# A change to a kernel

A Trainium2 kernel in Tile. Each change is traced through the code before it is run; then its result is given, and at the end why.

## The inputs

From the reference program:

~~~python
kernel_name = 'mk_adaln_attn_ffn_d1_seqx_r8_8ddb86'
~~~

The reference program's inputs, by name, type and shape:

~~~text
x: float32 [4, 256, 256]
fside_BxSxS_0: float32 [4, 256, 256]
cond_512: float32 [4, 64]
L0_cond_w: float32 [256]
L0_cond_u: float32 [256]
L0_attn_W_in: float32 [256, 256]
L0_attn_b_in: float32 [256]
L0_attn_W_gate: float32 [256, 256]
L0_attn_b_gate: float32 [256]
L0_attn_forget_lambda: float32 [256]
L0_cond2_w: float32 [256]
L0_cond2_u: float32 [256]
L0_ffn_w_router: float32 [8, 256]
L0_ffn_wg: float32 [8, 640, 256]
L0_ffn_wu: float32 [8, 640, 256]
L0_ffn_wd: float32 [8, 256, 640]
L0_ffn_sg: float32 [2, 640, 256]
L0_ffn_su: float32 [2, 640, 256]
L0_ffn_sd: float32 [2, 256, 640]
~~~

## The kernel

This version passes the check below.

~~~python
from contextlib import ExitStack
import concourse.bass as bass
import concourse.tile as tile
from concourse import mybir
from concourse.masks import make_identity
from concourse._compat import with_exitstack
F32 = mybir.dt.float32
AF = mybir.ActivationFunctionType
ALU = mybir.AluOpType
AX = mybir.AxisListType
PSUM = bass.MemoryType.PSUM
P = 128
B, T, C, TD = 4, 256, 256, 64
NT = B * T
NC = C // P
TH = 512
NH = NT // TH
BH = TH // T
E, I, NSH = 8, 640, 2
NI = I // P
NTT = NT // P
GU = 2 * NC * I
EXP_MIN = -88.0
W1, U1, B_IN, B_GATE, LAM, W2, U2 = range(7)
@with_exitstack
def adaln_attn_ffn(ctx: ExitStack, tc, xT, sideT, cond, par, wio, wr, wgu, wd, outT):
    nc = tc.nc
    const = ctx.enter_context(tc.tile_pool(name="const", bufs=1))
    keep = ctx.enter_context(tc.tile_pool(name="keep", bufs=1))
    front = ctx.enter_context(tc.tile_pool(name="front", bufs=1))
    small = ctx.enter_context(tc.tile_pool(name="small", bufs=1))
    wpool = ctx.enter_context(tc.tile_pool(name="weights", bufs=3))
    ffn = ctx.enter_context(tc.tile_pool(name="ffn", bufs=3))
    ps_gu = ctx.enter_context(tc.tile_pool(name="ps_gu", bufs=2, space=PSUM))
    ps_acc = ctx.enter_context(tc.tile_pool(name="ps_acc", bufs=1, space=PSUM))
    par_sb = const.tile([P, 7, NC], F32, name="par_sb")
    nc.sync.dma_start(par_sb, par)
    cond_sb = const.tile([P, B, TD], F32, name="cond_sb")
    nc.scalar.dma_start(cond_sb, cond.partition_broadcast(P))
    side = [keep.tile([P, NC, TH], F32, name=f"side{h}") for h in range(NH)]
    xs = [keep.tile([P, NC, TH], F32, name=f"x{h}") for h in range(NH)]
    wio_sb = const.tile([P, 2, NC, C], F32, name="wio_sb")
    wr_sb = const.tile([P, NC, E], F32, name="wr_sb")
    nc.sync.dma_start(side[0], sideT[:, :, 0:TH])
    nc.scalar.dma_start(xs[0], xT[:, :, 0:TH])
    nc.sync.dma_start(wio_sb, wio)
    nc.scalar.dma_start(wr_sb, wr)
    for h in range(1, NH):
        nc.sync.dma_start(side[h], sideT[:, :, bass.ts(h, TH)])
        nc.scalar.dma_start(xs[h], xT[:, :, bass.ts(h, TH)])
    def load_expert(s):
        gu = wpool.tile([P, 2, NC, I], F32, tag="gu", name=f"gu{s}")
        nc.sync.dma_start(gu, wgu[s])
        dn = wpool.tile([P, NI, C], F32, tag="dn", name=f"dn{s}")
        nc.sync.dma_start(dn, wd[s])
        return gu, dn
    ident = const.tile([P, P], F32, name="ident")
    make_identity(nc, ident)
    eps = const.tile([P, 1], F32, name="eps")
    nc.gpsimd.memset(eps, 1e-6)
    earlier = const.tile([P, 1, E, E], F32, name="earlier")
    nc.gpsimd.memset(earlier, 0.0)
    for e in range(1, E):
        nc.gpsimd.memset(earlier[:, :, e, 0:e], 1.0)
    def pcol(j):
        return par_sb[:, j, :]
    def tiny(name, n=NC):
        return small.tile([P, n], F32, name=name)
    tf = tiny("tf", B)
    nc.vector.tensor_reduce(tf, cond_sb, AX.X, ALU.add)
    nc.vector.tensor_scalar(tf, tf, EXP_MIN, None, ALU.max)
    nc.scalar.activation(tf, tf, AF.Exp, scale=-1.0)
    nc.vector.tensor_scalar(tf, tf, 1.0, None, ALU.add)
    nc.vector.reciprocal(tf, tf)
    half_tf = tiny("half_tf", B)
    nc.vector.tensor_scalar(half_tf, tf, 0.5, 0.5, ALU.mult, ALU.add)
    out_tf = const.tile([P, B], F32, name="out_tf")
    nc.vector.tensor_scalar(out_tf, tf, 0.2, 0.8, ALU.mult, ALU.add)
    decays = []
    for n, j in ((1, W1), (2, W2)):
        ew = tiny(f"ew{n}")
        nc.scalar.activation(ew, pcol(j), AF.Exp)
        nc.scalar.activation(ew, ew, AF.Exp, scale=-1.0)
        dec = const.tile([P, NC, B], F32, name=f"decay{n}")
        for c in range(NC):
            nc.vector.tensor_scalar(dec[:, c, :], half_tf, ew[:, c : c + 1], None, ALU.mult)
        decays.append(dec)
    lam = pcol(LAM)
    y = tiny("y")
    nc.vector.tensor_scalar(y, lam, -1.0, None, ALU.mult)
    nc.vector.tensor_tensor(y, y, lam, ALU.min)
    nc.scalar.activation(y, y, AF.Exp)
    s = tiny("s")
    nc.vector.tensor_scalar(s, y, 2.0, None, ALU.add)
    nc.vector.reciprocal(s, s)
    nc.vector.tensor_tensor(s, s, y, ALU.mult)
    s2 = tiny("s2")
    nc.vector.tensor_tensor(s2, s, s, ALU.mult)
    ser = tiny("ser")
    nc.vector.tensor_scalar(ser, s2, 1.0 / 17.0, None, ALU.mult)
    for k in (15, 13, 11, 9, 7, 5, 3):
        nc.vector.scalar_tensor_tensor(ser, ser, 1.0 / k, s2, ALU.add, ALU.mult)
    nc.vector.scalar_tensor_tensor(ser, ser, 1.0, s, ALU.add, ALU.mult)
    relu = tiny("relu")
    nc.vector.tensor_scalar(relu, lam, 0.0, None, ALU.max)
    sp = tiny("sp")
    nc.vector.scalar_tensor_tensor(sp, ser, 2.0, relu, ALU.mult, ALU.add)
    sp8 = const.tile([P, NC], F32, name="sp8")
    nc.vector.tensor_scalar(sp8, sp, -8.0, None, ALU.mult)
    sp4 = const.tile([P, NC], F32, name="sp4")
    nc.vector.tensor_scalar(sp4, sp, -4.0, None, ALU.mult)
    def exps(h):
        ek = front.tile([P, NC, TH], F32, tag="ek", name=f"ek{h}", bufs=2)
        nc.vector.tensor_scalar(ek, side[h], 30.0, None, ALU.min)
        nc.scalar.activation(ek, ek, AF.Exp)
        ekv = front.tile([P, NC, TH], F32, tag="ekv", name=f"ekv{h}", bufs=2)
        nc.gpsimd.tensor_tensor(ekv, ek, side[h], ALU.mult)
        ds = []
        for n, j in ((1, U1), (2, U2)):
            d = front.tile([P, NC, TH], F32, tag=f"d{n}", name=f"d{n}_{h}", bufs=2)
            for c in range(NC):
                nc.vector.tensor_scalar(
                    d[:, c, :], side[h][:, c, :], par_sb[:, j, c : c + 1], 30.0, ALU.add, ALU.min
                )
            nc.scalar.activation(d, d, AF.Exp)
            nc.gpsimd.tensor_tensor(d, d, ek, ALU.subtract)
            dv = front.tile([P, NC, TH], F32, tag=f"dv{n}", name=f"dv{n}_{h}", bufs=2)
            nc.gpsimd.tensor_tensor(dv, d, side[h], ALU.mult)
            ds.append((d, dv))
        return [(ek, ekv, *d) for d in ds]
    def quotient(h, n, ek, ekv, d, dv):
        sums = []
        for name, src, own in (("num", ekv, dv), ("den", ek, d)):
            f = front.tile([P, NC, TH], F32, tag="f" + name, name=f"f{name}{n}_{h}")
            r = front.tile([P, NC, TH], F32, tag="r" + name, name=f"r{name}{n}_{h}")
            for c in range(NC):
                for b in range(BH):
                    bb = h * BH + b
                    a = decays[n - 1][:, c, bb : bb + 1].to_broadcast([P, T])
                    cut = slice(b * T, (b + 1) * T)
                    fwd = src[:, c, cut]
                    nc.vector.tensor_tensor_scan(f[:, c, cut], a, fwd, 0.0, ALU.mult, ALU.add)
                    nc.vector.tensor_tensor_scan(
                        r[:, c, cut][:, ::-1], a, fwd[:, ::-1], 0.0, ALU.mult, ALU.add
                    )
            nc.vector.tensor_tensor(f, f, r, ALU.add)
            nc.vector.tensor_tensor(f, f, own, ALU.add)
            sums.append(f)
        num, den = sums
        nc.vector.tensor_scalar(den, den, 1e-8, None, ALU.max)
        nc.vector.reciprocal(den, den)
        q = front.tile([P, NC, TH], F32, tag=f"q{n}", name=f"q{n}_{h}")
        for b in range(BH):
            bb = h * BH + b
            cut = slice(b * T, (b + 1) * T)
            nc.vector.scalar_tensor_tensor(
                q[:, :, cut], num[:, :, cut], out_tf[:, bb : bb + 1], den[:, :, cut], ALU.mult, ALU.mult
            )
        return q
    def wkv_out(out, r, q, tag):
        sg = front.tile([P, NC, TH], F32, tag="sgr", name=f"sgr{tag}")
        nc.scalar.activation(sg, r, AF.Sigmoid)
        nc.gpsimd.tensor_tensor(out, sg, q, ALU.mult)
    x2 = [keep.tile([P, NC, TH], F32, name=f"x2_{h}") for h in range(NH)]
    xt = [keep.tile([P, NC, TH], F32, name=f"xt_{h}") for h in range(NH)]
    def recurrence(h, q):
        xc = front.tile([P, NC, TH], F32, tag="xc", name=f"xc{h}")
        wkv_out(xc, xs[h], q, f"a{h}")
        gate = front.tile([P, NC, TH], F32, tag="gate", name=f"gate{h}")
        xb = front.tile([P, NC, TH], F32, tag="xb", name=f"xb{h}")
        for which, dst, bias in ((1, gate, B_GATE), (0, xb, B_IN)):
            for m in range(NC):
                pg = ps_gu.tile([P, TH], F32, tag=("pu", "pg")[which], name=f"pio{which}_{h}_{m}")
                for k in range(NC):
                    nc.tensor.matmul(
                        pg, wio_sb[:, which, k, bass.ts(m, P)], xc[:, k, :],
                        start=(k == 0), stop=(k == NC - 1),
                    )
                nc.scalar.activation(dst[:, m, :], pg, AF.Sigmoid, bias=par_sb[:, bias, m : m + 1])
        nc.gpsimd.tensor_tensor(xb, xb, xc, ALU.mult)
        al = front.tile([P, NC, TH], F32, tag="al", name=f"al{h}")
        be = gate
        for m in range(NC):
            nc.scalar.activation(al[:, m, :], gate[:, m, :], AF.Exp, scale=sp8[:, m : m + 1])
        for m in range(NC):
            nc.scalar.activation(be[:, m, :], gate[:, m, :], AF.Tanh, scale=sp4[:, m : m + 1])
        for _ in range(2):
            nc.vector.scalar_tensor_tensor(be, al, 1.0, be, ALU.add, ALU.mult)
        nc.scalar.activation(be, be, AF.Sqrt, bias=eps, scale=-1.0)
        nc.vector.tensor_tensor(xb, xb, be, ALU.mult)
        hs = front.tile([P, NC, TH], F32, tag="sgr", name=f"hs{h}")
        for c in range(NC):
            for b in range(BH):
                cut = slice(b * T, (b + 1) * T)
                nc.vector.tensor_tensor_scan(
                    hs[:, c, cut], al[:, c, cut], xb[:, c, cut], 0.0, ALU.mult, ALU.add
                )
        nc.vector.tensor_tensor(x2[h], xs[h], hs, ALU.add)
    def route():
        pl = ps_gu.tile([P, NTT, E], F32, tag="pg", name="plogits")
        for t in range(NTT):
            h, at = divmod(t * P, TH)
            for k in range(NC):
                nc.tensor.matmul(
                    pl[:, t, :], xt[h][:, k, at : at + P], wr_sb[:, k, :], start=(k == 0), stop=(k == NC - 1)
                )
        sc = small.tile([P, NTT, E], F32, name="scores")
        nc.vector.tensor_scalar(sc, pl, EXP_MIN, None, ALU.max)
        nc.scalar.activation(sc, sc, AF.Exp, scale=-1.0)
        nc.vector.tensor_scalar(sc, sc, 1.0, None, ALU.add)
        nc.vector.reciprocal(sc, sc)
        full = [P, NTT, E, E]
        other = sc.unsqueeze(2).to_broadcast(full)
        mine = sc.unsqueeze(3).to_broadcast(full)
        gt = small.tile(full, F32, name="gt")
        eq = small.tile(full, F32, name="eq")
        nc.vector.tensor_tensor(gt, other, mine, ALU.is_gt)
        nc.vector.tensor_tensor(eq, other, mine, ALU.is_equal)
        nc.vector.tensor_tensor(eq, eq, earlier.to_broadcast(full), ALU.mult)
        nc.vector.tensor_tensor(gt, gt, eq, ALU.add)
        rank = small.tile([P, NTT, E], F32, name="rank")
        nc.vector.tensor_reduce(rank, gt, AX.X, ALU.add)
        comb = small.tile([P, NTT, E], F32, name="comb")
        nc.vector.scalar_tensor_tensor(comb, rank, 1.5, sc, ALU.is_lt, ALU.mult)
        total = small.tile([P, NTT, 1], F32, name="total")
        nc.vector.tensor_reduce(total, comb, AX.X, ALU.add)
        nc.vector.reciprocal(total, total)
        nc.vector.tensor_tensor(comb, comb, total.to_broadcast([P, NTT, E]), ALU.mult)
        return comb
    def spread(comb, e):
        cb = ffn.tile([P, NT], F32, tag="cb", name=f"cb{e}", bufs=2)
        for h in range(NH):
            pt = ps_gu.tile([P, TH], F32, tag=("pg", "pu")[h % 2], name=f"pcb{e}_{h}")
            for j in range(TH // P):
                t = h * (TH // P) + j
                nc.tensor.transpose(
                    pt[:, bass.ts(j, P)], comb[:, t, e : e + 1].to_broadcast([P, P]), ident
                )
            nc.scalar.copy(cb[:, bass.ts(h, TH)], pt)
        return cb
    acc = [
        [ps_acc.tile([P, TH], F32, tag=f"acc{h}_{m}", name=f"acc{h}_{m}") for m in range(NC)]
        for h in range(NH)
    ]
    first, last = (0, 0), (NSH + E - 1, NI - 1)
    def gate_up(s, h, i):
        gu = experts[s][0]
        name = f"{s}_{h}_{i}"
        pg = ps_gu.tile([P, TH], F32, tag="pg", name=f"pg{name}")
        pu = ps_gu.tile([P, TH], F32, tag="pu", name=f"pu{name}")
        for g, ps in ((0, pg), (1, pu)):
            for k in range(NC):
                nc.tensor.matmul(
                    ps, gu[:, g, k, bass.ts(i, P)], xt[h][:, k, :], start=(k == 0), stop=(k == NC - 1)
                )
        sg = ffn.tile([P, TH], F32, tag="sg", name=f"sg{name}")
        nc.scalar.activation(sg, pg, AF.Sigmoid)
        if s >= NSH:
            nc.gpsimd.tensor_tensor(sg, sg, combs[s][:, bass.ts(h, TH)], ALU.mult)
        act = ffn.tile([P, TH], F32, tag="act", name=f"act{name}")
        nc.vector.tensor_tensor(act, pg, sg, ALU.mult)
        nc.vector.tensor_tensor(act, pu, act, ALU.mult)
        return act
    def down(unit, act):
        s, h, i = unit
        for m in range(NC):
            nc.tensor.matmul(
                acc[h][m], experts[s][1][:, i, bass.ts(m, P)], act,
                start=((s, i) == first), stop=((s, i) == last),
            )
        if (s, i) == last:
            for m in range(NC):
                o = ffn.tile([P, TH], F32, tag="out", name=f"out{h}_{m}", bufs=2)
                nc.vector.tensor_tensor(o, acc[h][m], x2[h][:, m, :], ALU.add)
                nc.sync.dma_start(outT[:, m, bass.ts(h, TH)], o)
    pending = []
    def run(s, h):
        for i in range(NI):
            unit = s, h, i
            act = gate_up(*unit)
            if pending:
                down(*pending.pop())
            pending.append((unit, act))
    experts = {s: load_expert(s) for s in range(NSH)}
    combs = {}
    first_wkv, second_wkv = {}, {}
    def begin(h):
        first_wkv[h], second_wkv[h] = exps(h)
    def middle(h):
        recurrence(h, quotient(h, 1, *first_wkv[h]))
    def end(h):
        wkv_out(xt[h], x2[h], quotient(h, 2, *second_wkv[h]), f"b{h}")
    begin(0)
    middle(0)
    end(0)
    begin(1)
    run(0, 0)
    middle(1)
    run(1, 0)
    end(1)
    run(0, 1)
    comb = route()
    run(1, 1)
    for s in range(NSH, NSH + E):
        experts[s] = load_expert(s)
        combs[s] = spread(comb, s - NSH)
        for h in range(NH):
            run(s, h)
    down(*pending.pop())
def kernel(**inputs):
    import numpy as np
    import concourse.bacc as bacc
    from concourse.bass_utils import run_bass_kernel_spmd
    a = {k: np.asarray(v) for k, v in inputs.items()}
    def channels(v):
        return v.transpose(2, 0, 1).reshape(NC, P, NT).transpose(1, 0, 2)
    def contracted(w):
        *lead, m, k = w.shape
        w = np.moveaxis(w.reshape(*lead, m, k // P, P), -1, len(lead))
        return np.moveaxis(w, -1, -2)
    names = ["L0_cond_w", "L0_cond_u", "L0_attn_b_in", "L0_attn_b_gate", "L0_attn_forget_lambda", "L0_cond2_w", "L0_cond2_u"]
    arrays = {
        "xT": channels(a["x"]),
        "sideT": channels(a["fside_BxSxS_0"]),
        "cond": a["cond_512"],
        "par": np.stack([a[n].reshape(NC, P).T for n in names], axis=1),
        "wio": np.stack([contracted(a["L0_attn_W_in"]), contracted(a["L0_attn_W_gate"])], axis=1),
        "wr": contracted(a["L0_ffn_w_router"]),
        "wgu": np.stack(
            [
                contracted(np.concatenate([a["L0_ffn_sg"], a["L0_ffn_wg"]])),
                contracted(np.concatenate([a["L0_ffn_su"], a["L0_ffn_wu"]])),
            ],
            axis=2,
        ),
        "wd": contracted(np.concatenate([a["L0_ffn_sd"], a["L0_ffn_wd"]])),
    }
    arrays = {f"in_{k}": np.ascontiguousarray(v) for k, v in arrays.items()}
    nc = bacc.Bacc("TRN2", target_bir_lowering=False, num_devices=1)
    args = [
        nc.dram_tensor(n, v.shape, mybir.dt.from_np(v.dtype), kind="ExternalInput").ap()
        for n, v in arrays.items()
    ]
    out = nc.dram_tensor("outT", (P, NC, NT), F32, kind="ExternalOutput").ap()
    with tile.TileContext(nc) as tc:
        adaln_attn_ffn(tc, *args, out)
    r = run_bass_kernel_spmd(nc, [arrays], core_ids=[0])
    got = r.results[0]["outT"]
    return np.ascontiguousarray(got.transpose(1, 0, 2).reshape(C, B, T).transpose(1, 2, 0))
~~~

## The check

Each version is built for the chip and then run in the instruction-level simulator with its race detector on. The run must end, and the outputs must be finite and agree with the reference within bounds. A version can fail by a data race, a semaphore race, a deadlock, NaN or inf, wrong values, a read of memory that it has not written, or a refusal by the build. The simulator fills memory that was never written with NaN and refuses most reads of bytes that still belong to an earlier tile. Tile gives a tile its slot at its first write; tiles of one tag take their slots in the order in which the code first writes them, while other ready work may be reordered; a deadlock over slots is found when the kernel is built.

## Change 1, to the kernel above

~~~diff
--- before.py
+++ after.py
@@ -5,55 +5,71 @@
 from concourse.masks import make_identity
 from concourse._compat import with_exitstack
 F32 = mybir.dt.float32
+I32 = mybir.dt.int32
+U32 = mybir.dt.uint32
 AF = mybir.ActivationFunctionType
 ALU = mybir.AluOpType
 AX = mybir.AxisListType
 PSUM = bass.MemoryType.PSUM
+DRAM = bass.MemoryType.DRAM
+PE = mybir.EngineType.PE
 P = 128
 B, T, C, TD = 4, 256, 256, 64
 NT = B * T
 NC = C // P
-TH = 512
-NH = NT // TH
-BH = TH // T
+TB = T // P
 E, I, NSH = 8, 640, 2
 NI = I // P
 NTT = NT // P
 GU = 2 * NC * I
+WX = GU + NI * C
+NS = 2 * NTT + E - 1
+COMB, TOK = C, C + E
+ROW = C + 16
 EXP_MIN = -88.0
 W1, U1, B_IN, B_GATE, LAM, W2, U2 = range(7)
 @with_exitstack
-def adaln_attn_ffn(ctx: ExitStack, tc, xT, sideT, cond, par, wio, wr, wgu, wd, outT):
+def adaln_attn_ffn(ctx: ExitStack, tc, xT, sideT, cond, par, wio, wr, wall, out):
     nc = tc.nc
     const = ctx.enter_context(tc.tile_pool(name="const", bufs=1))
-    keep = ctx.enter_context(tc.tile_pool(name="keep", bufs=1))
-    front = ctx.enter_context(tc.tile_pool(name="front", bufs=1))
+    dram = ctx.enter_context(tc.tile_pool(name="dram", bufs=1, space=DRAM))
     small = ctx.enter_context(tc.tile_pool(name="small", bufs=1))
-    wpool = ctx.enter_context(tc.tile_pool(name="weights", bufs=3))
-    ffn = ctx.enter_context(tc.tile_pool(name="ffn", bufs=3))
-    ps_gu = ctx.enter_context(tc.tile_pool(name="ps_gu", bufs=2, space=PSUM))
-    ps_acc = ctx.enter_context(tc.tile_pool(name="ps_acc", bufs=1, space=PSUM))
+    ps_gu = ctx.enter_context(tc.tile_pool(name="ps_gu", bufs=4, space=PSUM))
+    ps_acc = ctx.enter_context(tc.tile_pool(name="ps_acc", bufs=2, space=PSUM))
+    ps_one = ctx.enter_context(tc.tile_pool(name="ps_one", bufs=2, space=PSUM))
+    early = ctx.enter_context(ExitStack())
+    load = early.enter_context(tc.tile_pool(name="load", bufs=2))
+    keep = early.enter_context(tc.tile_pool(name="keep", bufs=2))
     par_sb = const.tile([P, 7, NC], F32, name="par_sb")
     nc.sync.dma_start(par_sb, par)
     cond_sb = const.tile([P, B, TD], F32, name="cond_sb")
     nc.scalar.dma_start(cond_sb, cond.partition_broadcast(P))
-    side = [keep.tile([P, NC, TH], F32, name=f"side{h}") for h in range(NH)]
-    xs = [keep.tile([P, NC, TH], F32, name=f"x{h}") for h in range(NH)]
     wio_sb = const.tile([P, 2, NC, C], F32, name="wio_sb")
     wr_sb = const.tile([P, NC, E], F32, name="wr_sb")
-    nc.sync.dma_start(side[0], sideT[:, :, 0:TH])
-    nc.scalar.dma_start(xs[0], xT[:, :, 0:TH])
+    side, xs = {}, {}
+    def load_batch(b):
+        side[b] = load.tile([P, NC, T], F32, tag="side", name=f"side{b}")
+        nc.sync.dma_start(side[b], sideT[:, :, bass.ts(b, T)])
+        xs[b] = load.tile([P, NC, T], F32, tag="x", name=f"x{b}")
+        nc.scalar.dma_start(xs[b], xT[:, :, bass.ts(b, T)])
+    load_batch(0)
     nc.sync.dma_start(wio_sb, wio)
+    load_batch(1)
     nc.scalar.dma_start(wr_sb, wr)
-    for h in range(1, NH):
-        nc.sync.dma_start(side[h], sideT[:, :, bass.ts(h, TH)])
-        nc.scalar.dma_start(xs[h], xT[:, :, bass.ts(h, TH)])
-    def load_expert(s):
-        gu = wpool.tile([P, 2, NC, I], F32, tag="gu", name=f"gu{s}")
-        nc.sync.dma_start(gu, wgu[s])
-        dn = wpool.tile([P, NI, C], F32, tag="dn", name=f"dn{s}")
-        nc.sync.dma_start(dn, wd[s])
-        return gu, dn
+    shared = [const.tile([P, WX], F32, name=f"shared{s}") for s in range(NSH)]
+    for s in range(NSH):
+        nc.sync.dma_start(shared[s], wall[s])
+    experts = const.tile([P, E * WX], F32, name="experts")
+    def load_experts(first, last):
+        for e in range(first, last):
+            nc.sync.dma_start(experts[:, bass.ts(e, WX)], wall[NSH + e])
+    FRONT = 3
+    work = [
+        experts[:, (E - FRONT) * WX + k * NC * T : (E - FRONT) * WX + (k + 1) * NC * T].rearrange(
+            "p (c t) -> p c t", c=NC
+        )
+        for k in range(FRONT * WX // (NC * T))
+    ]
     ident = const.tile([P, P], F32, name="ident")
     make_identity(nc, ident)
     eps = const.tile([P, 1], F32, name="eps")
@@ -62,6 +78,26 @@
     nc.gpsimd.memset(earlier, 0.0)
     for e in range(1, E):
         nc.gpsimd.memset(earlier[:, :, e, 0:e], 1.0)
+    ones = const.tile([P, P], F32, name="ones")
+    nc.gpsimd.memset(ones, 1.0)
+    before = const.tile([P, P], F32, name="before")
+    nc.gpsimd.memset(before, 1.0)
+    nc.gpsimd.affine_select(
+        out=before, in_=before, pattern=[[1, P]], compare_op=ALU.is_gt, fill=0.0, base=0, channel_multiplier=-1
+    )
+    steps = const.tile([P, 1, NTT], F32, name="steps")
+    nc.gpsimd.iota(steps, [[0, 1], [P, NTT]], base=0, channel_multiplier=0, allow_small_or_imprecise_dtypes=True)
+    slots = const.tile([P, NS, 1], F32, name="slots")
+    nc.gpsimd.iota(slots, [[1, NS], [0, 1]], base=0, channel_multiplier=0, allow_small_or_imprecise_dtypes=True)
+    numbers = const.tile([P, 1, E], F32, name="numbers")
+    nc.gpsimd.iota(numbers, [[0, 1], [1, E]], base=0, channel_multiplier=0, allow_small_or_imprecise_dtypes=True)
+    rows = dram.tile([NS * P, ROW], F32, name="rows")
+    empty = const.tile([P, ROW], F32, name="empty")
+    nc.gpsimd.memset(empty, 0.0)
+    nc.gpsimd.iota(empty[:, TOK : TOK + 1].bitcast(I32), [[0, 1]], base=NT, channel_multiplier=1)
+    xtok = const.tile([P, NTT, ROW], F32, name="xtok")
+    nc.gpsimd.memset(xtok[:, :, C:], 0.0)
+    nc.gpsimd.iota(xtok[:, :, TOK].bitcast(I32), [[P, NTT]], base=0, channel_multiplier=1)
     def pcol(j):
         return par_sb[:, j, :]
     def tiny(name, n=NC):
@@ -90,223 +126,343 @@
     nc.vector.tensor_scalar(y, lam, -1.0, None, ALU.mult)
     nc.vector.tensor_tensor(y, y, lam, ALU.min)
     nc.scalar.activation(y, y, AF.Exp)
-    s = tiny("s")
-    nc.vector.tensor_scalar(s, y, 2.0, None, ALU.add)
-    nc.vector.reciprocal(s, s)
-    nc.vector.tensor_tensor(s, s, y, ALU.mult)
-    s2 = tiny("s2")
-    nc.vector.tensor_tensor(s2, s, s, ALU.mult)
-    ser = tiny("ser")
-    nc.vector.tensor_scalar(ser, s2, 1.0 / 17.0, None, ALU.mult)
-    for k in (15, 13, 11, 9, 7, 5, 3):
-        nc.vector.scalar_tensor_tensor(ser, ser, 1.0 / k, s2, ALU.add, ALU.mult)
-    nc.vector.scalar_tensor_tensor(ser, ser, 1.0, s, ALU.add, ALU.mult)
-    relu = tiny("relu")
-    nc.vector.tensor_scalar(relu, lam, 0.0, None, ALU.max)
-    sp = tiny("sp")
-    nc.vector.scalar_tensor_tensor(sp, ser, 2.0, relu, ALU.mult, ALU.add)
     sp8 = const.tile([P, NC], F32, name="sp8")
-    nc.vector.tensor_scalar(sp8, sp, -8.0, None, ALU.mult)
     sp4 = const.tile([P, NC], F32, name="sp4")
-    nc.vector.tensor_scalar(sp4, sp, -4.0, None, ALU.mult)
-    def exps(h):
-        ek = front.tile([P, NC, TH], F32, tag="ek", name=f"ek{h}", bufs=2)
-        nc.vector.tensor_scalar(ek, side[h], 30.0, None, ALU.min)
+    def softplus():
+        s = tiny("s")
+        nc.vector.tensor_scalar(s, y, 2.0, None, ALU.add)
+        nc.vector.reciprocal(s, s)
+        nc.vector.tensor_tensor(s, s, y, ALU.mult)
+        s2 = tiny("s2")
+        nc.vector.tensor_tensor(s2, s, s, ALU.mult)
+        ser = tiny("ser")
+        nc.vector.tensor_scalar(ser, s2, 1.0 / 17.0, None, ALU.mult)
+        for k in (15, 13, 11, 9, 7, 5, 3):
+            nc.vector.scalar_tensor_tensor(ser, ser, 1.0 / k, s2, ALU.add, ALU.mult)
+        nc.vector.scalar_tensor_tensor(ser, ser, 1.0, s, ALU.add, ALU.mult)
+        relu = tiny("relu")
+        nc.vector.tensor_scalar(relu, lam, 0.0, None, ALU.max)
+        sp = tiny("sp")
+        nc.vector.scalar_tensor_tensor(sp, ser, 2.0, relu, ALU.mult, ALU.add)
+        nc.vector.tensor_scalar(sp8, sp, -8.0, None, ALU.mult)
+        nc.vector.tensor_scalar(sp4, sp, -4.0, None, ALU.mult)
+    spare = list(work)
+    pairs = {n: [spare.pop(0) for _ in range(2)] for n in ("ek", "ekv", "d1", "d2", "dv1", "dv2")}
+    rev = {n: spare.pop(0) for n in ("num", "den")}
+    fwd = {(i, n): spare.pop(0) for i, n in ((1, "num"), (2, "num"), (0, "den"))}
+    xc, gate, xb, al = (spare.pop(0) for _ in range(4))
+    hs = fwd[0, "den"]
+    for r in rev.values():
+        nc.gpsimd.memset(r[:, :, T - 1 : T], 0.0)
+    def exps(b):
+        v = side[b]
+        ek, ekv = pairs["ek"][b % 2], pairs["ekv"][b % 2]
+        nc.gpsimd.tensor_scalar(ek, v, 30.0, None, ALU.min)
         nc.scalar.activation(ek, ek, AF.Exp)
-        ekv = front.tile([P, NC, TH], F32, tag="ekv", name=f"ekv{h}", bufs=2)
-        nc.gpsimd.tensor_tensor(ekv, ek, side[h], ALU.mult)
-        ds = []
+        nc.gpsimd.tensor_tensor(ekv, ek, v, ALU.mult)
         for n, j in ((1, U1), (2, U2)):
-            d = front.tile([P, NC, TH], F32, tag=f"d{n}", name=f"d{n}_{h}", bufs=2)
+            d, dv = pairs[f"d{n}"][b % 2], pairs[f"dv{n}"][b % 2]
             for c in range(NC):
-                nc.vector.tensor_scalar(
-                    d[:, c, :], side[h][:, c, :], par_sb[:, j, c : c + 1], 30.0, ALU.add, ALU.min
+                nc.gpsimd.tensor_scalar(d[:, c, :], v[:, c, :], par_sb[:, j, c : c + 1], 30.0, ALU.add, ALU.min)
+            nc.scalar.activation(d, d, AF.Exp)
+            nc.gpsimd.tensor_tensor(dv, d, v, ALU.mult)
+    def quotient(b, n):
+        sums = {}
+        for name, src, own in (
+            ("den", pairs["ek"][b % 2], pairs[f"d{n}"][b % 2]),
+            ("num", pairs["ekv"][b % 2], pairs[f"dv{n}"][b % 2]),
+        ):
+            f = fwd[n if name == "num" else 0, name]
+            r = rev[name]
+            for c in range(NC):
+                a = decays[n - 1][:, c, b : b + 1].to_broadcast([P, T - 1])
+                nc.vector.tensor_tensor_scan(
+                    r[:, c, 0 : T - 1][:, ::-1], src[:, c, 1:T][:, ::-1], a, 0.0, ALU.add, ALU.mult
                 )
-            nc.scalar.activation(d, d, AF.Exp)
-            nc.gpsimd.tensor_tensor(d, d, ek, ALU.subtract)
-            dv = front.tile([P, NC, TH], F32, tag=f"dv{n}", name=f"dv{n}_{h}", bufs=2)
-            nc.gpsimd.tensor_tensor(dv, d, side[h], ALU.mult)
-            ds.append((d, dv))
-        return [(ek, ekv, *d) for d in ds]
-    def quotient(h, n, ek, ekv, d, dv):
-        sums = []
-        for name, src, own in (("num", ekv, dv), ("den", ek, d)):
-            f = front.tile([P, NC, TH], F32, tag="f" + name, name=f"f{name}{n}_{h}")
-            r = front.tile([P, NC, TH], F32, tag="r" + name, name=f"r{name}{n}_{h}")
+            nc.gpsimd.tensor_tensor(own, own, r, ALU.add)
             for c in range(NC):
-                for b in range(BH):
-                    bb = h * BH + b
-                    a = decays[n - 1][:, c, bb : bb + 1].to_broadcast([P, T])
-                    cut = slice(b * T, (b + 1) * T)
-                    fwd = src[:, c, cut]
-                    nc.vector.tensor_tensor_scan(f[:, c, cut], a, fwd, 0.0, ALU.mult, ALU.add)
-                    nc.vector.tensor_tensor_scan(
-                        r[:, c, cut][:, ::-1], a, fwd[:, ::-1], 0.0, ALU.mult, ALU.add
-                    )
-            nc.vector.tensor_tensor(f, f, r, ALU.add)
+                a = decays[n - 1][:, c, b : b + 1].to_broadcast([P, T])
+                nc.vector.tensor_tensor_scan(f[:, c, :], a, src[:, c, :], 0.0, ALU.mult, ALU.add)
+            sums[name] = f, own
+            yield
+        for name in ("den", "num"):
+            f, own = sums[name]
             nc.vector.tensor_tensor(f, f, own, ALU.add)
-            sums.append(f)
-        num, den = sums
+        num, den = sums["num"][0], sums["den"][0]
         nc.vector.tensor_scalar(den, den, 1e-8, None, ALU.max)
+        yield
         nc.vector.reciprocal(den, den)
-        q = front.tile([P, NC, TH], F32, tag=f"q{n}", name=f"q{n}_{h}")
-        for b in range(BH):
-            bb = h * BH + b
-            cut = slice(b * T, (b + 1) * T)
-            nc.vector.scalar_tensor_tensor(
-                q[:, :, cut], num[:, :, cut], out_tf[:, bb : bb + 1], den[:, :, cut], ALU.mult, ALU.mult
-            )
-        return q
-    def wkv_out(out, r, q, tag):
-        sg = front.tile([P, NC, TH], F32, tag="sgr", name=f"sgr{tag}")
-        nc.scalar.activation(sg, r, AF.Sigmoid)
-        nc.gpsimd.tensor_tensor(out, sg, q, ALU.mult)
-    x2 = [keep.tile([P, NC, TH], F32, name=f"x2_{h}") for h in range(NH)]
-    xt = [keep.tile([P, NC, TH], F32, name=f"xt_{h}") for h in range(NH)]
-    def recurrence(h, q):
-        xc = front.tile([P, NC, TH], F32, tag="xc", name=f"xc{h}")
-        wkv_out(xc, xs[h], q, f"a{h}")
-        gate = front.tile([P, NC, TH], F32, tag="gate", name=f"gate{h}")
-        xb = front.tile([P, NC, TH], F32, tag="xb", name=f"xb{h}")
+        yield
+        nc.vector.scalar_tensor_tensor(num, num, out_tf[:, b : b + 1], den, ALU.mult, ALU.mult)
+    x2, xt = {}, {}
+    def gates(b):
+        nc.scalar.activation(xc, xs[b], AF.Sigmoid)
+        nc.gpsimd.tensor_tensor(xc, xc, fwd[1, "num"], ALU.mult)
         for which, dst, bias in ((1, gate, B_GATE), (0, xb, B_IN)):
+            pio = ps_one.tile([P, NC, T], F32, tag="one", name=f"pio{which}_{b}")
             for m in range(NC):
-                pg = ps_gu.tile([P, TH], F32, tag=("pu", "pg")[which], name=f"pio{which}_{h}_{m}")
                 for k in range(NC):
                     nc.tensor.matmul(
-                        pg, wio_sb[:, which, k, bass.ts(m, P)], xc[:, k, :],
+                        pio[:, m, :], wio_sb[:, which, k, bass.ts(m, P)], xc[:, k, :],
                         start=(k == 0), stop=(k == NC - 1),
                     )
-                nc.scalar.activation(dst[:, m, :], pg, AF.Sigmoid, bias=par_sb[:, bias, m : m + 1])
+            for m in range(NC):
+                nc.scalar.activation(dst[:, m, :], pio[:, m, :], AF.Sigmoid, bias=par_sb[:, bias, m : m + 1])
         nc.gpsimd.tensor_tensor(xb, xb, xc, ALU.mult)
-        al = front.tile([P, NC, TH], F32, tag="al", name=f"al{h}")
-        be = gate
         for m in range(NC):
             nc.scalar.activation(al[:, m, :], gate[:, m, :], AF.Exp, scale=sp8[:, m : m + 1])
         for m in range(NC):
-            nc.scalar.activation(be[:, m, :], gate[:, m, :], AF.Tanh, scale=sp4[:, m : m + 1])
-        for _ in range(2):
-            nc.vector.scalar_tensor_tensor(be, al, 1.0, be, ALU.add, ALU.mult)
-        nc.scalar.activation(be, be, AF.Sqrt, bias=eps, scale=-1.0)
-        nc.vector.tensor_tensor(xb, xb, be, ALU.mult)
-        hs = front.tile([P, NC, TH], F32, tag="sgr", name=f"hs{h}")
+            nc.scalar.activation(gate[:, m, :], gate[:, m, :], AF.Tanh, scale=sp4[:, m : m + 1])
+        nc.scalar.activation(xc, al, AF.Square, bias=1.0)
+        nc.gpsimd.tensor_tensor(gate, gate, xc, ALU.mult)
+        nc.scalar.activation(gate, gate, AF.Sqrt, bias=eps, scale=-1.0)
+    def recurrence(b):
+        nc.vector.tensor_tensor(xb, xb, gate, ALU.mult)
         for c in range(NC):
-            for b in range(BH):
-                cut = slice(b * T, (b + 1) * T)
-                nc.vector.tensor_tensor_scan(
-                    hs[:, c, cut], al[:, c, cut], xb[:, c, cut], 0.0, ALU.mult, ALU.add
-                )
-        nc.vector.tensor_tensor(x2[h], xs[h], hs, ALU.add)
-    def route():
-        pl = ps_gu.tile([P, NTT, E], F32, tag="pg", name="plogits")
-        for t in range(NTT):
-            h, at = divmod(t * P, TH)
+            nc.vector.tensor_tensor_scan(hs[:, c, :], al[:, c, :], xb[:, c, :], 0.0, ALU.mult, ALU.add)
+        x2[b] = keep.tile([P, NC, T], F32, tag="x2", name=f"x2_{b}")
+        nc.vector.tensor_tensor(x2[b], xs[b], hs, ALU.add)
+        xt[b] = keep.tile([P, NC, T], F32, tag="xt", name=f"xt_{b}")
+        nc.scalar.activation(xt[b], x2[b], AF.Sigmoid)
+        nc.gpsimd.tensor_tensor(xt[b], xt[b], fwd[2, "num"], ALU.mult)
+    full = [P, TB, E, E]
+    ranks = const.tile([P, NTT, E], F32, name="ranks")
+    upto = const.tile([P, NTT + 1, E], F32, name="upto")
+    nc.gpsimd.memset(upto[:, 0, :], 0.0)
+    chosen = const.tile([P, NTT + 1, E], F32, name="chosen")
+    nc.gpsimd.memset(chosen[:, NTT, :], 0.0)
+    def route(b):
+        pl = ps_one.tile([P, TB, E], F32, tag="one", name=f"plogits{b}")
+        for j in range(TB):
             for k in range(NC):
                 nc.tensor.matmul(
-                    pl[:, t, :], xt[h][:, k, at : at + P], wr_sb[:, k, :], start=(k == 0), stop=(k == NC - 1)
+                    pl[:, j, :], xt[b][:, k, bass.ts(j, P)], wr_sb[:, k, :], start=(k == 0), stop=(k == NC - 1)
                 )
-        sc = small.tile([P, NTT, E], F32, name="scores")
+        at = slice(b * TB, (b + 1) * TB)
+        sc = small.tile([P, TB, E], F32, tag="scores", name=f"scores{b}")
         nc.vector.tensor_scalar(sc, pl, EXP_MIN, None, ALU.max)
         nc.scalar.activation(sc, sc, AF.Exp, scale=-1.0)
         nc.vector.tensor_scalar(sc, sc, 1.0, None, ALU.add)
         nc.vector.reciprocal(sc, sc)
-        full = [P, NTT, E, E]
         other = sc.unsqueeze(2).to_broadcast(full)
         mine = sc.unsqueeze(3).to_broadcast(full)
-        gt = small.tile(full, F32, name="gt")
-        eq = small.tile(full, F32, name="eq")
+        gt = small.tile(full, F32, tag="gt", name=f"gt{b}")
+        eq = small.tile(full, F32, tag="eq", name=f"eq{b}")
         nc.vector.tensor_tensor(gt, other, mine, ALU.is_gt)
         nc.vector.tensor_tensor(eq, other, mine, ALU.is_equal)
         nc.vector.tensor_tensor(eq, eq, earlier.to_broadcast(full), ALU.mult)
         nc.vector.tensor_tensor(gt, gt, eq, ALU.add)
-        rank = small.tile([P, NTT, E], F32, name="rank")
+        rank = ranks[:, at, :]
         nc.vector.tensor_reduce(rank, gt, AX.X, ALU.add)
-        comb = small.tile([P, NTT, E], F32, name="comb")
+        comb = small.tile([P, TB, E], F32, tag="comb", name=f"comb{b}")
         nc.vector.scalar_tensor_tensor(comb, rank, 1.5, sc, ALU.is_lt, ALU.mult)
-        total = small.tile([P, NTT, 1], F32, name="total")
+        total = small.tile([P, TB, 1], F32, tag="total", name=f"total{b}")
         nc.vector.tensor_reduce(total, comb, AX.X, ALU.add)
         nc.vector.reciprocal(total, total)
-        nc.vector.tensor_tensor(comb, comb, total.to_broadcast([P, NTT, E]), ALU.mult)
-        return comb
-    def spread(comb, e):
-        cb = ffn.tile([P, NT], F32, tag="cb", name=f"cb{e}", bufs=2)
-        for h in range(NH):
-            pt = ps_gu.tile([P, TH], F32, tag=("pg", "pu")[h % 2], name=f"pcb{e}_{h}")
-            for j in range(TH // P):
-                t = h * (TH // P) + j
-                nc.tensor.transpose(
-                    pt[:, bass.ts(j, P)], comb[:, t, e : e + 1].to_broadcast([P, P]), ident
+        nc.vector.tensor_tensor(
+            xtok[:, at, COMB : COMB + E], comb, total.to_broadcast([P, TB, E]), ALU.mult
+        )
+        nc.vector.tensor_scalar(chosen[:, at, :], rank, 1.5, None, ALU.is_lt)
+        for t in range(b * TB, (b + 1) * TB):
+            nc.vector.tensor_tensor(upto[:, t + 1, :], upto[:, t, :], chosen[:, t, :], ALU.add)
+    def token_rows(b):
+        at = slice(b * TB, (b + 1) * TB)
+        px = ps_one.tile([P, TB, C], F32, tag="one", name=f"pxt{b}")
+        for j in range(TB):
+            for k in range(NC):
+                nc.tensor.transpose(px[:, j, bass.ts(k, P)], xt[b][:, k, bass.ts(j, P)], ident)
+        nc.scalar.copy(xtok[:, at, 0:C], px)
+        pb = ps_one.tile([P, TB, C], F32, tag="one", name=f"px2{b}")
+        for j in range(TB):
+            for k in range(NC):
+                nc.tensor.transpose(pb[:, j, bass.ts(k, P)], x2[b][:, k, bass.ts(j, P)], ident)
+        base = keep.tile([P, TB, C], F32, tag="base", name=f"base{b}")
+        nc.scalar.copy(base, pb)
+        return base
+    def shared_units(b):
+        acc = [ps_acc.tile([P, C], F32, tag="acc", name=f"acc{b}_{j}") for j in range(TB)]
+        pending = []
+        def down():
+            if pending:
+                s, i, act = pending.pop()
+                for j in range(TB):
+                    nc.tensor.matmul(
+                        acc[j], act[:, bass.ts(j, P)], shared[s][:, GU + i * C : GU + (i + 1) * C],
+                        start=((s, i) == (0, 0)), stop=((s, i) == (NSH - 1, NI - 1)),
+                    )
+        for s in range(NSH):
+            gu = shared[s][:, 0:GU].rearrange("p (g k i) -> p g k i", g=2, k=NC)
+            for i in range(NI):
+                ps = ps_gu.tile([P, 2, T], F32, tag="gu", name=f"psh{b}_{s}_{i}")
+                for g in range(2):
+                    for k in range(NC):
+                        nc.tensor.matmul(
+                            ps[:, g, :], gu[:, g, k, bass.ts(i, P)], xt[b][:, k, :],
+                            start=(k == 0), stop=(k == NC - 1),
+                        )
+                act = keep.tile([P, T], F32, tag="act", name=f"act{b}_{s}_{i}", bufs=3)
+                nc.scalar.activation(act, ps[:, 0, :], AF.Silu)
+                nc.vector.tensor_tensor(act, ps[:, 1, :], act, ALU.mult)
+                down()
+                pending.append((s, i, act))
+                yield
+        down()
+        base = bases[b]
+        for j in range(TB):
+            nc.vector.tensor_tensor(base[:, j, :], acc[j], base[:, j, :], ALU.add)
+        nc.sync.dma_start(out[b * T : (b + 1) * T, :].rearrange("(j p) c -> p j c", p=P), base)
+    bases = {}
+    where = const.tile([P, 2, NTT], I32, name="where")
+    mine = const.tile([P, NS, E], F32, name="mine")
+    eid = const.tile([P, NS], I32, name="eid")
+    def places():
+        pp = ps_one.tile([P, NTT + 1, E], F32, tag="one", name="pplaces")
+        nc.tensor.matmul(pp, ones, upto, start=True, stop=False)
+        nc.tensor.matmul(pp, before, chosen, start=False, stop=True)
+        count = small.tile([P, E], F32, name="count")
+        nc.vector.tensor_copy(count, pp[:, NTT, :])
+        more = small.tile([P, E, NTT], F32, name="more")
+        nc.vector.tensor_tensor(
+            more, count.unsqueeze(2).to_broadcast([P, E, NTT]), steps.to_broadcast([P, E, NTT]), ALU.is_gt
+        )
+        used = small.tile([P, 1, E], F32, name="used")
+        nc.vector.tensor_reduce(used[:, 0, :], more, AX.X, ALU.add)
+        lower = small.tile([P, E, E], F32, name="lower")
+        nc.vector.tensor_tensor(lower, earlier[:, 0, :, :], used.to_broadcast([P, E, E]), ALU.mult)
+        begin = small.tile([P, 1, E], F32, name="begin")
+        nc.vector.tensor_reduce(begin[:, 0, :], lower, AX.X, ALU.add)
+        place = small.tile([P, NTT, E], F32, name="place")
+        nc.vector.scalar_tensor_tensor(
+            place, begin.to_broadcast([P, NTT, E]), float(P), pp[:, 0:NTT, :], ALU.mult, ALU.add
+        )
+        for k in range(2):
+            own = small.tile([P, NTT, E], F32, tag="own", name=f"own{k}", bufs=2)
+            nc.vector.scalar_tensor_tensor(own, ranks, float(k), place, ALU.is_equal, ALU.mult)
+            flat = small.tile([P, NTT], F32, tag="flat", name=f"flat{k}", bufs=2)
+            nc.vector.tensor_reduce(flat, own, AX.X, ALU.add)
+            nc.vector.tensor_copy(where[:, k, :], flat)
+        end = small.tile([P, 1, E], F32, name="end")
+        nc.vector.tensor_tensor(end, begin, used, ALU.add)
+        ge = small.tile([P, NS, E], F32, name="ge")
+        all_ = [P, NS, E]
+        nc.vector.tensor_tensor(mine, slots.to_broadcast(all_), begin.to_broadcast(all_), ALU.is_ge)
+        nc.vector.tensor_tensor(ge, slots.to_broadcast(all_), end.to_broadcast(all_), ALU.is_lt)
+        nc.vector.tensor_tensor(mine, mine, ge, ALU.mult)
+        nc.vector.tensor_tensor(ge, mine, numbers.to_broadcast(all_), ALU.mult)
+        number = small.tile([P, NS], F32, name="number")
+        nc.vector.tensor_reduce(number, ge, AX.X, ALU.add)
+        nc.vector.tensor_copy(eid, number)
+    def scatter():
+        done = []
+        for t in range(NTT):
+            for k in range(2):
+                i = nc.gpsimd.indirect_dma_start(
+                    out=rows[:, :],
+                    out_offset=bass.IndirectOffsetOnAxis(ap=where[:, k, t : t + 1].bitcast(U32), axis=0),
+                    in_=xtok[:, t, :],
+                    in_offset=None,
+                    bounds_check=NS * P - 1,
+                    oob_is_err=False,
                 )
-            nc.scalar.copy(cb[:, bass.ts(h, TH)], pt)
-        return cb
-    acc = [
-        [ps_acc.tile([P, TH], F32, tag=f"acc{h}_{m}", name=f"acc{h}_{m}") for m in range(NC)]
-        for h in range(NH)
-    ]
-    first, last = (0, 0), (NSH + E - 1, NI - 1)
-    def gate_up(s, h, i):
-        gu = experts[s][0]
-        name = f"{s}_{h}_{i}"
-        pg = ps_gu.tile([P, TH], F32, tag="pg", name=f"pg{name}")
-        pu = ps_gu.tile([P, TH], F32, tag="pu", name=f"pu{name}")
-        for g, ps in ((0, pg), (1, pu)):
-            for k in range(NC):
-                nc.tensor.matmul(
-                    ps, gu[:, g, k, bass.ts(i, P)], xt[h][:, k, :], start=(k == 0), stop=(k == NC - 1)
-                )
-        sg = ffn.tile([P, TH], F32, tag="sg", name=f"sg{name}")
-        nc.scalar.activation(sg, pg, AF.Sigmoid)
-        if s >= NSH:
-            nc.gpsimd.tensor_tensor(sg, sg, combs[s][:, bass.ts(h, TH)], ALU.mult)
-        act = ffn.tile([P, TH], F32, tag="act", name=f"act{name}")
-        nc.vector.tensor_tensor(act, pg, sg, ALU.mult)
-        nc.vector.tensor_tensor(act, pu, act, ALU.mult)
-        return act
-    def down(unit, act):
-        s, h, i = unit
-        for m in range(NC):
-            nc.tensor.matmul(
-                acc[h][m], experts[s][1][:, i, bass.ts(m, P)], act,
-                start=((s, i) == first), stop=((s, i) == last),
-            )
-        if (s, i) == last:
-            for m in range(NC):
-                o = ffn.tile([P, TH], F32, tag="out", name=f"out{h}_{m}", bufs=2)
-                nc.vector.tensor_tensor(o, acc[h][m], x2[h][:, m, :], ALU.add)
-                nc.sync.dma_start(outT[:, m, bass.ts(h, TH)], o)
-    pending = []
-    def run(s, h):
+                tc.declare_no_dep(i.ins, group="scatter", reason="distinct rows")
+                tc.add_to_no_dep_group("scatter", i.ins)
+    def slot(s):
+        e = nc.values_load(
+            eid[0:1, s : s + 1], engines=[PE], min_val=0, max_val=E - 1,
+            skip_runtime_bounds_check_because="a sum of one-hot numbers below E",
+        )
+        xr = ffn.tile([P, ROW], F32, tag="xr", name=f"xr{s}", bufs=3)
+        nc.sync.dma_start(xr, rows[bass.ts(s, P), :])
+        px = ps_one.tile([P, NC, P], F32, tag="one", name=f"pxg{s}")
+        for k in range(NC):
+            nc.tensor.transpose(px[:, k, :], xr[:, bass.ts(k, P)], ident)
+        xg = ffn.tile([P, NC, P], F32, tag="xg", name=f"xg{s}", bufs=2)
+        nc.scalar.copy(xg, px)
+        share = ffn.tile([P, E], F32, tag="share", name=f"share{s}", bufs=2)
+        nc.vector.tensor_tensor(share, xr[:, COMB : COMB + E], mine[:, s, :], ALU.mult)
+        w = ffn.tile([P, 1], F32, tag="w", name=f"w{s}", bufs=2)
+        nc.vector.tensor_reduce(w, share, AX.X, ALU.add)
+        def weights(at, n):
+            return experts[:, bass.ds(e * WX + at, n)]
+        acts = []
+        for i0 in range(0, NI, 2):
+            n = min(2, NI - i0) * P
+            ps = ps_gu.tile([P, 2, 2 * P], F32, tag="gu", name=f"psl{s}_{i0}")
+            for g in range(2):
+                for k in range(NC):
+                    nc.tensor.matmul(
+                        ps[:, g, 0:n], xg[:, k, :], weights((g * NC + k) * I + i0 * P, n),
+                        start=(k == 0), stop=(k == NC - 1),
+                    )
+            act = ffn.tile([P, 2 * P], F32, tag="gact", name=f"gact{s}_{i0}", bufs=6)
+            nc.scalar.activation(act[:, 0:n], ps[:, 0, 0:n], AF.Silu)
+            nc.vector.tensor_tensor(act[:, 0:n], ps[:, 1, 0:n], act[:, 0:n], ALU.mult)
+            acts.append((act, i0, n // P))
+        yield
+        columns = []
+        for act, i0, n in acts:
+            pa = ps_one.tile([P, 2, P], F32, tag="one", name=f"pact{s}_{i0}")
+            for i in range(n):
+                nc.tensor.transpose(pa[:, i, :], act[:, bass.ts(i, P)], ident)
+            ta = ffn.tile([P, 2, P], F32, tag="ta", name=f"ta{s}_{i0}", bufs=4)
+            nc.vector.tensor_copy(ta[:, 0:n, :], pa[:, 0:n, :])
+            columns += [ta[:, i, :] for i in range(n)]
+        py = ps_acc.tile([P, C], F32, tag="acc", name=f"py{s}")
         for i in range(NI):
-            unit = s, h, i
-            act = gate_up(*unit)
-            if pending:
-                down(*pending.pop())
-            pending.append((unit, act))
-    experts = {s: load_expert(s) for s in range(NSH)}
-    combs = {}
-    first_wkv, second_wkv = {}, {}
-    def begin(h):
-        first_wkv[h], second_wkv[h] = exps(h)
-    def middle(h):
-        recurrence(h, quotient(h, 1, *first_wkv[h]))
-    def end(h):
-        wkv_out(xt[h], x2[h], quotient(h, 2, *second_wkv[h]), f"b{h}")
-    begin(0)
-    middle(0)
-    end(0)
-    begin(1)
-    run(0, 0)
-    middle(1)
-    run(1, 0)
-    end(1)
-    run(0, 1)
-    comb = route()
-    run(1, 1)
-    for s in range(NSH, NSH + E):
-        experts[s] = load_expert(s)
-        combs[s] = spread(comb, s - NSH)
-        for h in range(NH):
-            run(s, h)
-    down(*pending.pop())
+            nc.tensor.matmul(py, columns[i], weights(GU + i * C, C), start=(i == 0), stop=(i == NI - 1))
+        ys = ffn.tile([P, C], F32, tag="ys", name=f"ys{s}", bufs=2)
+        nc.vector.tensor_scalar(ys, py, w, None, ALU.mult)
+        nc.gpsimd.indirect_dma_start(
+            out=out[:, :],
+            out_offset=bass.IndirectOffsetOnAxis(ap=xr[:, TOK : TOK + 1].bitcast(U32), axis=0),
+            in_=ys,
+            in_offset=None,
+            bounds_check=NT + P - 1,
+            oob_is_err=True,
+            compute_op=ALU.add,
+        )
+    def first_part(b):
+        yield from quotient(b, 1)
+        gates(b)
+        if b + 1 < B:
+            exps(b + 1)
+        yield
+        yield from quotient(b, 2)
+        yield
+        recurrence(b)
+        if b + 2 < B:
+            load_batch(b + 2)
+        yield
+        route(b)
+        bases[b] = token_rows(b)
+    exps(0)
+    softplus()
+    for _ in first_part(0):
+        pass
+    nc.sync.dma_start(rows[:, :].rearrange("(s p) r -> p s r", p=P), empty.unsqueeze(1).to_broadcast([P, NS, ROW]))
+    nc.sync.dma_start(out[NT : NT + P, :], empty[:, 0:C])
+    load_experts(0, E - FRONT)
+    for b in range(B):
+        units = shared_units(b)
+        if b + 1 < B:
+            for _ in first_part(b + 1):
+                next(units, None)
+        else:
+            load_experts(E - FRONT, E)
+            places()
+            scatter()
+        for _ in units:
+            pass
+    early.close()
+    ffn = ctx.enter_context(tc.tile_pool(name="ffn", bufs=2, reuse_waits="tile"))
+    late = None
+    for s in range(NS):
+        parts = slot(s)
+        next(parts)
+        if late is not None:
+            next(late, None)
+        late = parts
+    next(late, None)
 def kernel(**inputs):
     import numpy as np
     import concourse.bacc as bacc
@@ -318,6 +474,8 @@
         *lead, m, k = w.shape
         w = np.moveaxis(w.reshape(*lead, m, k // P, P), -1, len(lead))
         return np.moveaxis(w, -1, -2)
+    def flat(w):
+        return w.reshape(NSH + E, P, -1)
     names = ["L0_cond_w", "L0_cond_u", "L0_attn_b_in", "L0_attn_b_gate", "L0_attn_forget_lambda", "L0_cond2_w", "L0_cond2_u"]
     arrays = {
         "xT": channels(a["x"]),
@@ -326,14 +484,14 @@
         "par": np.stack([a[n].reshape(NC, P).T for n in names], axis=1),
         "wio": np.stack([contracted(a["L0_attn_W_in"]), contracted(a["L0_attn_W_gate"])], axis=1),
         "wr": contracted(a["L0_ffn_w_router"]),
-        "wgu": np.stack(
+        "wall": np.concatenate(
             [
-                contracted(np.concatenate([a["L0_ffn_sg"], a["L0_ffn_wg"]])),
-                contracted(np.concatenate([a["L0_ffn_su"], a["L0_ffn_wu"]])),
+                flat(contracted(np.concatenate([a["L0_ffn_sg"], a["L0_ffn_wg"]]))),
+                flat(contracted(np.concatenate([a["L0_ffn_su"], a["L0_ffn_wu"]]))),
+                flat(contracted(np.concatenate([a["L0_ffn_sd"], a["L0_ffn_wd"]]))),
             ],
             axis=2,
         ),
-        "wd": contracted(np.concatenate([a["L0_ffn_sd"], a["L0_ffn_wd"]])),
     }
     arrays = {f"in_{k}": np.ascontiguousarray(v) for k, v in arrays.items()}
     nc = bacc.Bacc("TRN2", target_bir_lowering=False, num_devices=1)
@@ -341,9 +499,9 @@
         nc.dram_tensor(n, v.shape, mybir.dt.from_np(v.dtype), kind="ExternalInput").ap()
         for n, v in arrays.items()
     ]
-    out = nc.dram_tensor("outT", (P, NC, NT), F32, kind="ExternalOutput").ap()
+    out = nc.dram_tensor("outT", (NT + P, C), F32, kind="ExternalOutput").ap()
     with tile.TileContext(nc) as tc:
         adaln_attn_ffn(tc, *args, out)
     r = run_bass_kernel_spmd(nc, [arrays], core_ids=[0])
     got = r.results[0]["outT"]
-    return np.ascontiguousarray(got.transpose(1, 0, 2).reshape(C, B, T).transpose(1, 2, 0))
+    return np.ascontiguousarray(got[:NT].reshape(B, T, C))
~~~

### Trace

**Step 1. Hunks in order.**
- Constants: TH, NH and BH go. WX = 2560 + 1280 = 3840, NS = 2·8 + 7 = 23, COMB = 256, TOK = 264, ROW = 272.
- Pools: a DRAM pool; PSUM `ps_gu` 4, `ps_acc` 2, `ps_one` 2; `load` and `keep` sit under `early`.
- Loads: batches of 256 tokens; `shared`; resident `experts`; 22 `work` views in the last three expert slots.
- Constants for routing: `before`, `ones`, iotas, `rows`, `empty`, `xtok`.
- `exps`, `quotient`, `gates`, `recurrence` per batch on `work` views.
- `route`, `token_rows`, `shared_units`, `places`, `scatter`, `slot`: each token goes to its two chosen experts, with scatter-add into `out`.
- Driver: generators interleaved; `early.close()`, then pool `ffn`.
- Host: `wall`, and `out` of shape (1152, 256).

**Step 2. Space.** `experts` is 8·15360 = 122880 B and `shared` 30720 B. `xtok` is 8704 B, `wio_sb` 4096 B, and the other constants are roughly 7 KB. `load` holds 4·2048 and `keep` 6·2048 + 3·1024 = 15360 B. With the small tiles this is under 200 KB, some 10 KB below the 208 KiB the Trainium skill's SBUF page gives. `ffn` takes about 17.6 KB where `early` held 23.5 KB. PSUM: 4 + 2 + 2 = 8 banks, and `[P, 2, T]` is 512 fp32, one bank. It fits.

**Step 3. `work` views.** FRONT·WX // 512 = 11520 // 512 = 22; the takers are 12 + 2 + 3 + 4 = 21. They overlay experts 5 to 7. Does `load_experts(E - FRONT, E)` overwrite live data? It is traced at b = 3, after `first_part(3)` has finished in the b = 2 trip; it writes the same tile, so Tile orders it behind the last readers. The earlier load of experts 0 to 4 does not overlap the views.

**Step 4. The reverse scan.** The old calls establish state = (data0 op0 state) op1 data1. The new call has data0 = src[1:T] reversed, add, then mult by a: r[t] = a(src[t+1] + r[t+1]). This excludes the diagonal. Old: f + r_incl + (d − ek). New: f + r_excl + d. These are equal, and `dv = d*v` matches likewise. Is r[255] written? `nc.gpsimd.memset(r[:, :, T - 1 : T], 0.0)` writes it and no scan touches it again.

**Step 5. Reuse between batches.** `exps(b + 1)` writes index (b+1)%2 while `quotient(b, 2)` reads b%2. `fwd[0,"den"]` becomes `hs` only after `quotient(b, 2)` consumed it. `xc` is rewritten by Square only after `xb*xc`; same-tile tracking holds that. The value: gate = tanh·(1+al)², then sqrt(eps − gate), as before. `bias=1.0` is an immediate; the ScalarE page allows immediate scale and bias.

**Step 6. Tags and the generators.** `first_part` yields 4 + 1 + 4 + 1 + 1 = 11 times; `shared_units` yields 10, so the eleventh `next(units, None)` runs its tail. That tail needs `bases[b]`, set when `first_part(b)` ended a trip earlier. `load_batch(b + 2)` comes after the last read of `xs[b]`. For `xt`, `x2` and `base`, two slots serve b and b+1, and b+2 comes after b is finished. `act` has at most two live of three. acc{b+1} is first written after acc{b} was evacuated in code order. No slot cycle appears.

**Step 7. Accumulation flags.** The PSUM page warns that a start clears the bits of the whole bank. In `pio`, `ps` and `pl`, each group finishes k = 1 before the next starts in that bank, so only finished data lies there. The interleaved groups `acc[0]` and `acc[1]` are separate tiles, hence separate banks. `pp` has one group of two matmuls over [P, 9, 8].

**Step 8. Places.** `before[k, m]` is 1 where m − k > 0, so `before.T @ chosen` counts earlier partitions; `ones.T @ upto` adds earlier tiles; row 8 gives the total because `chosen[:, NTT]` is zero. `more` counts 0, 128, ..., 896 below count, which is ceil(count/128), at most 8. The sum of used tiles is at most 16 + 7 = 23 = NS. Largest place: 22·128 + 127 = 2943 = the bounds check. Ranks 0 and 1 are unique because ties go to the earlier expert. Values are small integers, exact in fp32.

**Step 9. Rows.** `xtok` columns 256 on are cleared, the id P·t + p goes to column 264, and `comb` to 256–263. Padding rows carry id 1024 + p and zeros. All 2944 rows are initialised before the scatter. The scatters are declared independent; is that true? Each (token, k) has its own place, so their rows are distinct. The read `rows[bass.ts(s, P)]` must follow all sixteen; the group is named only for scatter instructions, so the read keeps its edges as far as the printed lines show. How the builder keeps sixteen unordered writers is not printed.

**Step 10. Slots.** `weights((g*NC+k)*I + i0*P, n)` matches `wall`, which is gate (k,i), up (k,i), down (i,c). The trips are i0 = 0, 2, 4 with n = 256, 256, 128; the last reads only `[0:128]`. e is at most 7, so the end stays within 8·WX. Unused slots get e = 0, zero rows, w = 0. Two slots are in flight: `gact` 3 + 3 = 6, `w` 2, `xr` 2 of 3, `ta` 3 of 4. The last slot is finished by the closing `next(late, None)`.

**Step 11. Scatter-add into `out`.** The DMA page warns that repeated indices in one DMA lose additions. A slot holds one expert, whose tokens are distinct, and padding ids 1024 + p are distinct by partition. Successive accumulates all name `out[:, :]`, so Tile has an overlap to order, as with the `base` writes and the zeroed pad rows. The largest id is 1151 = NT + P − 1.

**Step 12. Operand legality.** GpSimd works only on SBUF here: `gate`, `xb`, `d`, `own`. Each VectorE instruction has at most one PSUM input: `place` takes `pp` with `begin`, the products take `ps` with `act`, and `base` takes `acc`. The accumulating DMA is issued from GpSimd, as required. Bitcasts keep 4 bytes. `mine` inside `route` is local and does not shadow the outer tile.

**Step 13. Pool change.** `early.close()` comes after all units; `ffn` reuses those bytes under `reuse_waits="tile"`. The final `base` DMA may still be reading then, so any new tile on its bytes has to wait on it; that option names such waits, though its body is not shown.

**Step 14. Weighing.** No printed line gives a wrong index, an unwritten read or a slot cycle. The riskiest new access is the read of `rows` behind the grouped scatters, closed by unique places from `ranks` and by the group holding scatters only. Residual risk lies in a race report there or a builder check. The forecast is a pass.

Verdict before the run: it passes the check (chance of passing: 75 in 100).

### Result

The version passed the check. It also gave the right result on a Trainium2 chip.

## Why change 1 passed

A near version read memory that it had not written, or went out of bounds:

~~~text
RuntimeError: Attempt to read data for sbuf tensor sp8_159 (id: 35) accessed memory that's uninitialized
~~~

From that version to this one:

~~~diff
--- before.py
+++ after.py
@@ -230,5 +230,6 @@
     upto = const.tile([P, NTT + 1, E], F32, name="upto")
     nc.gpsimd.memset(upto[:, 0, :], 0.0)
-    chosen = const.tile([P, NTT, E], F32, name="chosen")
+    chosen = const.tile([P, NTT + 1, E], F32, name="chosen")
+    nc.gpsimd.memset(chosen[:, NTT, :], 0.0)
     def route(b):
         pl = ps_one.tile([P, TB, E], F32, tag="one", name=f"plogits{b}")
@@ -318,5 +319,5 @@
         pp = ps_one.tile([P, NTT + 1, E], F32, tag="one", name="pplaces")
         nc.tensor.matmul(pp, ones, upto, start=True, stop=False)
-        nc.tensor.matmul(pp[:, 0:NTT, :], before, chosen, start=False, stop=True, skip_group_check=True)
+        nc.tensor.matmul(pp, before, chosen, start=False, stop=True)
         count = small.tile([P, E], F32, name="count")
         nc.vector.tensor_copy(count, pp[:, NTT, :])
@@ -426,6 +427,4 @@
         if b + 1 < B:
             exps(b + 1)
-        if b == 0:
-            softplus()
         yield
         yield from quotient(b, 2)
@@ -438,4 +437,5 @@
         bases[b] = token_rows(b)
     exps(0)
+    softplus()
     for _ in first_part(0):
         pass
~~~

The new easy break is the move of the sp8 and sp4 writes into `softplus()`. Before the change, both were written inline ahead of every use; now the place of the call decides.

`gates(b)` reads `scale=sp8[:, m : m + 1]` and then `sp4`. Here `softplus()` stands after `exps(0)` and before `for _ in first_part(0)`, so VectorE's writes are traced before ScalarE's reads in `gates(0)`, and Tile orders the reads behind them.

In the near version the call sat under `if b == 0:` in `first_part`, after `gates(b)` and `exps(b + 1)`. `gates(0)` had then already read both tiles. The message names sp8 as uninitialized. It names no instruction, but the Exp loop over `al` in `gates` is the only printed reader of sp8. The other lines that differ, on `chosen` and `pp`, touch neither sp8 nor sp4. Tile keeps the traced order of conflicting accesses and cannot turn a later write into the source of an earlier read. The rule comes from the code order and the message.

Of the other new risks, these are closed by printed lines: places are distinct, the largest is 2943 = `NS * P - 1`, and each slot adds distinct token ids.

The trace in hindsight. The forecast was right. One harmless clause is false: Step 12 says that `mine` inside `route` does not shadow the outer tile, but the local name does shadow it there; it only leaves the outer tile unchanged. Recounted: 22 views with 21 taken, 11 yields against 10, NS = 23, largest place 2943, largest id 1151.

The trace has a gap: Step 1 omits the move into `softplus()`, and no step asks who writes sp8 and sp4 before `gates(0)`. Step 14's "an unwritten read" was therefore denied without the check that mattered most, and its riskiest access was the read of `rows`.

Steps 9 and 13 rested on builder behaviour that is not printed, the no-dependency group and `reuse_waits="tile"`. The passing run settles both for the check. The chip gave the right result too, without proving each ordering.

To carry over. When inline setup becomes a function called amid generator-driven stages, find the first trip that reads each tile it fills and confirm that the call is traced before that read.
